# Gated cross-attention and feed-forward network with residuals on eight token blocks

A Trainium2 kernel in raw Bass, and a series of changes to it. Each change is traced through the code, then its result is given.

The kernel takes eight blocks of 256 tokens through a normalised, gated cross-attention with a residual, a gated first feed-forward layer, two hidden layers and a last product added back to `xs`. Block 0 goes through the attention in two halves of 128 tokens, in P[2] and P[5], while later blocks alternate between P[2] and P[3] through `side(b)`. The first layer's groups rotate over six PSUM banks, and each hidden layer is computed as seven block products whose sums alternate between `H[0]` and `H[1]`. The tensor engine multiplies, the scalar engine applies the activations and copies, the vector engine does statistics, gating and sums, and GpSimd computes inverse deviations and loads weights. Counting semaphores alone order the engines, and a plain fallback runs if the flag in `ft` is not zero.

## The inputs

The reference program's inputs, by name, type and shape:

~~~text
x: float32 [8, 256, 256]
ctx_1024: float32 [8, 120, 256]
L0_ffn_w1_w: float32 [1024, 256]
L0_ffn_w1_s: float32 [1024]
L0_ffn_w2_w: float32 [1024, 256]
L0_ffn_w2_s: float32 [1024]
L0_ffn_h1_w: float32 [1024, 1024]
L0_ffn_h1_s: float32 [1024]
L0_ffn_h2_w: float32 [1024, 1024]
L0_ffn_h2_s: float32 [1024]
L0_ffn_w3_w: float32 [256, 1024]
L0_ffn_w3_s: float32 [256]
~~~

## The kernel

This version passes the check below. Parts that the changes do not touch are left out, as marked.

~~~python
import concourse.bass as bass
from concourse import mybir
from contextlib import ExitStack
NB = 8
TB = 256
D = 256
S = 120
F = 1024
NT = 4
TT = 512
NC = 2
EPS = 1e-5
NP = 7
ORDER = {0: (0, 5, 1, 2, 3, 4, 6), 1: (0, 1, 2, 3, 4, 5, 6)}
FRESH = {0: (0, 1), 1: (0, 1, 5)}
BLOCK = {0: 0, 5: 1, 6: 3}
STORED = {2: 0, 3: 1, 4: 2, 1: 3}
FILLED = {(0, 0): 0, (0, 1): 28, (0, 2): 56, (1, 0): 72, (1, 1): 100, (1, 2): 128, (2, 0): 144}
ENTRIES = {(0, 0): 0, (0, 1): 7, (0, 2): 14, (1, 0): 15, (1, 1): 22, (1, 2): 29}
RING = 8
WRING = 3
SMALL = 1.0 / 32
GUARDS = 6
TURN = ((4, 5, 6, 7, 0, 1), (6, 7, 0, 1, 4, 5))
TURN0 = (6, 7, 0, 1, 4, 5)
FIRST = (0, 1, 4, 5)
SETS = ((6, 7, 0, 1), (2, 3, 4, 5))
SPIN = (18, 1, 1, 2)
def xattn_ffn(nc, x, ctx_tok, ctx_feat, w12, h1, h2, w3, cols, s3, out):
    f32, f32r, u16, i32 = mybir.dt.float32, mybir.dt.float32r, mybir.dt.uint16, mybir.dt.int32
    bf16, f16 = mybir.dt.bfloat16, mybir.dt.float16
    ALU, ACT = mybir.AluOpType, mybir.ActivationFunctionType
    AX = mybir.AxisListType
    ctx = ExitStack()
    with ctx:
        def sb(name, shape, dt, where=ctx):
            return where.enter_context(nc.sbuf_tensor(name, shape, dt))
        def sem(name):
            return ctx.enter_context(nc.semaphore(name))
# ... lines 40 to 44 left out
        fl = sb("fl", [128, 22 + GUARDS], f32)
        mag = sb("mag", [128, 24], f32)
        most = sb("most", [128, 3], f32)
        ft = sb("ft", [1, 2], f32)
        spare = sb("spare", [128, 2], f32)
        pad = sb("pad", [128, 256], bf16)
        early = ExitStack()
        with early:
            gw = {n: sb(f"g_{n}", sh, f32, early) for n, sh in
                  (("w1", [128, 2, F]), ("w2", [128, 2, F]), ("h1", [128, 4, 4, 512]), ("h2", [128, 4, 4, 512]),
                   ("w3", [128, 8, D]))}
            gx = sb("gx", [128, 2, D], f32, early)
            gct = sb("gct", [S, D], f32, early)
# ... lines 58 to 64 left out
            ghh = sb("ghh", [S, TB], f32, early)
            gX = sb("gX", [128, 2, TB], f32, early)
            gSL = sb("gSL", [128, TB], f32, early)
            gA = sb("gA", [128, 8, TB], f32, early)
            gB = sb("gB", [128, 8, TB], f32, early)
            gy = sb("gy", [128, 2, D], f32, early)
        xs = sb("xs", [128, 16, D], f32)
        H = [sb("H0", [128, 8, 2, TT], f32), sb("H1", [128, 8, 2, TT], f32)]
        TH = sb("TH", [128, RING, TT], f16)
        TL = sb("TL", [128, RING, TT], f32r)
        WR = [sb(f"WR{i}", [128, 4 * 512], f32r) for i in range(WRING)]
        WB = [sb(f"WB{i}", [128, 4 * 512], bf16) for i in range(WRING)]
        W12 = sb("W12", [128, 2, 2, 2, 512], f32r)
        X = sb("X", [128, 2, 2, 2, TT], f32r)
        SLY = sb("SLY", [128, 4, TT], f32)
        SL, Y = SLY[:, 0:2, :], SLY[:, 2:4, :]
# ... lines 81 to 89 left out
        wS = {n: nc.dram_tensor(f"blocks_{n}", [len(STORED), 128, 4, 512], bf16, kind="Internal").ap() for n in ("h1", "h2")}
        P = [ctx.enter_context(nc.psum_tensor(f"P{i}", [128, 512], f32)) for i in range(8)]
# ... lines 92 to 100 left out
        s_S = [sem(f"s_S{i}") for i in range(4)]
        s_w = [sem(f"s_w{i}") for i in range(WRING)]
        s_wb = [sem(f"s_wb{i}") for i in range(WRING)]
        s_conv, s_th = sem("s_conv"), sem("s_th")
        s_q, s_qa, s_most, s_gd = sem("s_q"), sem("s_qa"), sem("s_most"), sem("s_gd")
        s_chk = [sem(f"s_chk{i}") for i in range(4)]
        s_id, s_one, s_mh, s_eps, s_pad = sem("s_id"), sem("s_one"), sem("s_mh"), sem("s_eps"), sem("s_pad")
        s_st = [sem("s_st1"), sem("s_st2")]
        s_mv = [sem("s_mv1"), sem("s_mv2")]
        s_rs = [sem("s_rs1"), sem("s_rs2")]
        s_xn = [sem("s_xn1"), sem("s_xn2")]
        s_tr = [sem("s_tr1"), sem("s_tr2")]
        s_xt, s_gl, s_X0 = sem("s_xt"), sem("s_gl"), sem("s_X0")
        s_s, s_o = sem("s_s"), sem("s_o")
        e_mv, e_rs, e_xn, e_tr, e_xt, e_s = (sem(f"e_{n}") for n in ("mv", "rs", "xn", "tr", "xt", "s"))
        e_gl, e_h, e_o, e_x2, e_X0 = (sem(f"e_{n}") for n in ("gl", "h", "o", "x2", "X0"))
        s_h, s_x2, s_X1 = sem("s_h"), sem("s_x2"), sem("s_X1")
        s_mm1, s_sl, s_g = sem("s_mm1"), sem("s_sl"), sem("s_g")
        s_td, s_hi, s_lo, s_tf, s_pre = sem("s_td"), sem("s_hi"), sem("s_lo"), sem("s_tf"), sem("s_pre")
        s_p, s_sn, s_cd, s_ge = sem("s_p"), sem("s_sn"), sem("s_cd"), sem("s_ge")
        s_m4, s_y, s_y2, s_out = sem("s_m4"), sem("s_y"), sem("s_y2"), sem("s_out")
        s_ab, s_fl, s_fp, s_ft = sem("s_ab"), sem("s_fl"), sem("s_fp"), sem("s_ft")
# ... lines 123 to 126 left out
        x_v = x.rearrange("(b p j) d -> b p j d", j=2, p=128)
        out_v = out.rearrange("(b p j) d -> b p j d", j=2, p=128)
        def side(b):
            return P[2 + b % 2]
        def piece(j):
            return P[(2, 5)[j]]
        def half_done(eng, j, early, n, late):
            if j == 0:
                eng.wait_ge(early, n)
            else:
                eng.wait_ge(late, 1)
        def gate_no(t, m, p=1):
            return 8 * p + m if t == 0 else 8 + 8 * t + m
        def bank1(t, i, p=1):
            return P[(TURN0 if (t, p) == (0, 0) else TURN[t % 2])[i % 6]]
        def tokens1(t, p):
            return slice(p * TB, (p + 1) * TB) if t == 0 else slice(0, TT)
        LOWER_FIRST = {(0, 2), (0, 4)} | {(1, p) for p in (0, 2, 4, 6)}
        def nth(L, s):
            return ORDER[L].index(s)
        def fill(c, L, s, kk):
            return FILLED[c, L] + 4 * nth(L, s) + kk
        def fill4(c, half, k):
            return FILLED[c, 2] + 8 * (1 - half) + k
        def source(c, L):
            return H[(c + L) % 2]
        def target(c, L):
            return H[(c + L + 1) % 2]
        def layer_no(c, L):
            return 2 * c + L
        def bank(c, L, s, m):
            if L == 0 and s in (0, 5):
                return P[FIRST[m]]
            return P[SETS[(s + L) % 2][m]]
        def entry(c, L, s):
            return ENTRIES[c, L] + nth(L, s)
# ... lines 163 to 167 left out
        def consumed(eng, t, i, p=1):
            eng.wait_ge((s_sl, s_g)[i % 2], gate_no(t, i // 2, p) + 1)
        def consumed_last(eng, t, n):
            consumed(eng, t, max(i for i in range(16) if TURN[t % 2][i % 6] == n))
        KEPT = {0: 0, 1: 4, 2: 8}
        ADDED = {(0, 0): 0, (0, 1): 8, (1, 0): 20, (1, 1): 28}
        TOTAL = {(0, 1): 0, (1, 1): 4, (0, 0): 8}
        def kept(eng, c, L, s, m):
            eng.wait_ge(s_sn, 12 * layer_no(c, L) + KEPT[s] + m + 1)
        def added(eng, c, L, blk, m):
            eng.wait_ge(s_cd, ADDED[c, L] + TOTAL[blk] + m + 1)
        MADE = 1
        def weights_in(eng, r):
            if r == MADE:
                eng.wait_ge(s_conv, 2)
            else:
                eng.wait_ge(s_w[r % WRING], 16 * (r // WRING + (0 if r % WRING == MADE else 1)))
        def upper_weights_in(eng, r):
            eng.wait_ge(s_wb[r % WRING], 16 * (r // WRING + 1))
        GELU = ({(0, 0): 0, (0, 1): 4, (1, 1): 8, (1, 0): 12}, {(0, 1): 0, (1, 1): 4, (0, 0): 8, (1, 0): 12})
        def gelu_done(eng, c, L, k, half):
            eng.wait_ge(s_ge, 16 * (2 * c + L) + GELU[L][k // 4, half] + k % 4 + 1)
# ... lines 190 to 194 left out
        PLAIN = {0: (0, 0), 3: (1, 1), 5: (1, 0)}
        SUMS = {1: ((0, 1), (0, 0), (0, 0), 0), 2: ((1, 1), (0, 0), (0, 0), 4), 6: ((1, 0), (0, 0), (0, 0), 8),
                4: ((1, 1), (0, 1), (0, 1), 12)}
        def tile(buf, block, kk):
            return buf[:, 4 * block[0] + kk, block[1], :]
        PAIRS = ((0, 0), (0, 1), (1, 1), (1, 0))
        def raw(p):
            L, a = PAIRS[p]
            return H[L][:, 4 * a:4 * a + 4, 1, :].bitcast(bf16)
        def raw_left(eng, p):
            eng.wait_ge(s_S[p], 16)
        def operand(c, L, s, kk):
            return tile(source(c, L), PLAIN[s] if s in PLAIN else SUMS[s][2], kk)
        TESTS = 22
        BESIDE = {(0, 0, 6): (0, 1), (0, 1, 0): (2,), (0, 1, 1): (3,), (0, 1, 2): (4,), (0, 1, 3): (5,),
# ... lines 210 to 213 left out
        def beside(c, L, s):
            return BESIDE.get((c, L, s), ())
# ... lines 216 to 239 left out
        def _(eng):
            def load_x(b):
                eng.dma_start(xs[:, 2 * b:2 * b + 2, :], x_v[b]).then_inc(s_x[b], 16)
            def load_cf(t):
                if t >= 2:
                    eng.wait_ge(s_s, 2 * (t - 1))
                eng.dma_start(cf[:, t % 2, :, :, :], ctx_feat[:, t, :, :, :]).then_inc(s_cf[t], 16)
            def load_ct(t):
                if t >= 2:
                    eng.wait_ge(s_o, 2 * (t - 1))
                eng.dma_start(ct[:, t % 2, :, :], ctx_tok[:, 2 * t:2 * t + 2, :]).then_inc(s_ct[t], 16)
# ... lines 251 to 315 left out
            with eng.If(v != 0):
                eng.wait_ge(s_out, 16 * (NB + 2))
                for v_, n in enumerate(("w1", "w2")):
                    for i in range(2):
# ... lines 320 to 322 left out
                for b in range(NB):
# ... lines 324 to 329 left out
                    eng.dma_start(out_v[b], gx[:, :, :]).then_inc(g_out, 16)
                eng.wait_ge(g_out, 16 * NB)
            eng.wait_ge(s_out, 16 * (NB + 2))
        @block.gpsimd
        def _(eng):
            eng.memset(mhalf[:, :], -0.5).then_inc(s_mh, 1)
            eng.memset(ident[:, :], 0.0).then_inc(s_id, 1)
            eng.wait_ge(s_id, 1)
            eng.affine_select(out=ident[:, :], in_=ident[:, :], compare_op=ALU.not_equal, fill=1.0,
# ... lines 339 to 341 left out
            def rstd(norm, b):
                eng.wait_ge(s_mv[norm], b + 1)
                eng.tensor_tensor(rs[:, norm, b % 4, :], mv[:, norm, b % 4, :, 1], mhalf[:, :], ALU.pow).then_inc(s_rs[norm], 1)
            def rstd_half(norm, j):
                half_done(eng, j, e_mv, norm + 1, s_mv[norm])
                eng.tensor_tensor(rs[:, norm, 0, j:j + 1], mv[:, norm, 0, j, 1:2], mhalf[:, 0:1],
                                  ALU.pow).then_inc(e_rs if j == 0 else s_rs[norm], 1)
            def load_w12(i):
                eng.dma_start(W12[:, i, :, :, :], w12[:, i, :, :, :]).then_inc(s_w12[i], 16)
            def place(r):
                return WR[r % WRING][:, :]
            def upper_place(r):
                return WB[r % WRING][:, :]
            def load_block(r, w, blk):
                if r >= WRING:
                    reuse(eng, r - WRING)
                eng.dma_start(place(r).rearrange("p (k o) -> p k o", k=4), w[:, :, blk, :]).then_inc(s_w[r % WRING], 16)
            def load_upper_block(r, w, blk):
                if r >= WRING:
                    reuse_upper(eng, r - WRING)
                eng.dma_start(upper_place(r).rearrange("p (k o) -> p k o", k=4), w[:, :, blk, :]).then_inc(s_wb[r % WRING], 16)
            def load_w(c, L, s):
                load_upper_block(entry(c, L, s), (h1, h2)[L], BLOCK[s])
                load_block(entry(c, L, s), (h1, h2)[L], BLOCK[s])
# ... lines 366 to 371 left out
            def load_raw(p):
                L, a = PAIRS[p]
                for k in range(2):
                    eng.dma_start(raw(p)[:, :, k * 512:(k + 1) * 512], (h1, h2)[L][:, 2 * a + k, :, :]).then_inc(s_raw[p], 16)
# ... lines 376 to 386 left out
            rstd_half(0, 0)
            rstd_half(0, 1)
            for i in range(2):
                load_w12(i)
            rstd(0, 1)
            eng.wait_ge(s_rs[0], 2)
            eng.tensor_scalar(xn[0][:, 1, 0, :], xs[:, 2, :], mv[:, 0, 1, 0, 0:1], rs[:, 0, 1, 0:1],
                              ALU.subtract, ALU.mult).then_inc(e_xn, 1)
            rstd_half(1, 0)
            rstd_half(1, 1)
            rstd(1, 1)
            load_upper_block(0, h1, BLOCK[0])
            rstd(0, 2)
            load_upper_block(MADE, h1, BLOCK[5])
# ... lines 401 to 440 left out
            with eng.If(v != 0):
                for b in range(NB):
                    for norm in range(2):
                        n = 2 * b + norm + 1
                        eng.wait_ge(g_mv, n)
                        eng.tensor_scalar(grs[:, :], gmv[:, :, 1], EPS, None, ALU.add).then_inc(g_ve, 1)
                        eng.wait_ge(g_ve, n)
                        eng.tensor_tensor(grs[:, :], grs[:, :], mhalf[:, :], ALU.pow).then_inc(g_rs, 1)
        @block.scalar
        def _(eng):
            def magnitude(i):
                eng.wait_ge(s_chk[i % 4], 16 * (i // 4 + 1))
                eng.activation(tested(i), tested(i), ACT.Abs).then_inc(s_ab, 1)
            def table(func):
                eng.activation(spare[:, :], mhalf[:, :], func)
            def copy_t(b):
                eng.wait_ge(s_tr[0], b + 1)
                if b >= 2:
                    eng.wait_ge(s_s, b - 1)
                eng.activation(xt[:, b % 2, :, :], side(b)[:, :].rearrange("p (c t) -> p c t", c=2),
                               ACT.Copy).then_inc(s_xt, 1)
            def act_s(b):
                eng.wait_ge(s_s, b + 1)
                if b >= 2:
                    eng.wait_ge(s_h, b - 1)
                eng.activation(gl[:, b % 2, :], side(b)[0:S, 0:TB], ACT.Gelu_apprx_tanh).then_inc(s_gl, 1)
            def first(b):
                t = b // 2
# ... lines 469 to 471 left out
                eng.activation(X[:, t % 2, 0, :, (b % 2) * TB:(b % 2 + 1) * TB],
                               side(b)[:, :].rearrange("p (c t) -> p c t", c=2), ACT.Copy).then_inc(s_X0, 1)
            def copy_half(j):
                half_done(eng, j, e_tr, 1, s_tr[0])
                eng.activation(xt[:, 0, :, j * 128:(j + 1) * 128], piece(j)[:, 0:TB].rearrange("p (c t) -> p c t", c=2),
                               ACT.Copy).then_inc(e_xt if j == 0 else s_xt, 1)
            def act_half(j):
                half_done(eng, j, e_s, 1, s_s)
                eng.activation(gl[:, 0, j * 128:(j + 1) * 128], piece(j)[0:S, 0:128],
                               ACT.Gelu_apprx_tanh).then_inc(e_gl if j == 0 else s_gl, 1)
            def first_half(j):
                half_done(eng, j, e_tr, 2, s_tr[1])
                eng.activation(X[:, 0, 0, :, j * 128:(j + 1) * 128], piece(j)[:, 0:TB].rearrange("p (c t) -> p c t", c=2),
                               ACT.Copy).then_inc(e_X0 if j == 0 else s_X0, 1)
            def silu(t, m, p=1):
                g = gate_no(t, m, p)
                eng.wait_ge(s_mm1, 2 * g + 1)
# ... lines 489 to 494 left out
            def hi(c, L, s, kk):
# ... lines 496 to 500 left out
                if f >= RING:
                    eng.wait_ge(s_th, f - RING + 1)
                    eng.wait_ge(s_lo, f - RING + 1)
                eng.activation(TH[:, f % RING, :], operand(c, L, s, kk), ACT.Copy).then_inc(s_hi, 1)
            def hi4(c, half, k):
                f = fill4(c, half, k)
                gelu_done(eng, c, 1, k, half)
                eng.wait_ge(s_th, f - RING + 1)
                eng.wait_ge(s_lo, f - RING + 1)
                eng.activation(TH[:, f % RING, :], target(c, 1)[:, k, half, :], ACT.Copy, scale=SMALL).then_inc(s_hi, 1)
            def make_rounded(half):
                eng.wait_ge(s_wb[MADE], 16)
                at = slice(half * 1024, (half + 1) * 1024)
                eng.activation(WR[MADE][:, at], WB[MADE][:, at], ACT.Copy).then_inc(s_conv, 1)
            def snap(c, L, s, m):
                to = ({0: (1, 0), 1: (1, 1), 2: (0, 1)}, {0: (0, 0), 1: (1, 0), 2: (0, 1)})[L][s]
                product_done(eng, c, L, s, m)
                if (c, L, s) in ((0, 0, 1), (0, 0, 2)):
                    raw_left(eng, s + 1)
                eng.activation(tile(target(c, L), to, m), bank(c, L, s, m)[:, :], ACT.Copy).then_inc(s_sn, 1)
            def put_back(c, m):
                consumed_last(eng, 2 * c + 1, SETS[0][m])
                eng.activation(bank(c, 0, 2, m)[:, :], tile(target(c, 0), (1, 0), m), ACT.Copy).then_inc(s_pre, 1)
            def gelu(c, L, blk, m):
                col = 16 + 8 * L + 4 * blk[0] + m
# ... lines 526 to 601 left out
            def layer1(t):
                for m in range(8 if t == 0 else 0):
                    silu(0, m, 0)
                    if m == 4:
                        first(1)
                    if m == 6:
                        copy_t(2)
                for m in range(8):
                    silu(t, m)
                    if t == 0 and m == 5:
                        copy_t(3)
                    if t == 2 and m in (3, 4):
                        copy_t(3 + m)
                    if t % 2 == 0 and m % 2 == 1:
                        hi(t // 2, 0, 0, m // 2)
                    if t % 2 == 1 and 3 <= m <= 6:
                        hi(t // 2, 0, 1, m - 3)
                    if (t, m) in BESIDE1:
                        magnitude(BESIDE1[t, m])
            table(ACT.Gelu_apprx_tanh)
            copy_half(0)
            copy_half(1)
            act_half(0)
            act_half(1)
            copy_t(1)
            act_s(1)
            first_half(0)
            first_half(1)
            table(ACT.Silu)
            eng.wait_ge(s_sc, 16)
            layer1(0)
            early_products(0)
            layer1(1)
            late_products(0)
            for c in range(NC):
# ... lines 637 to 657 left out
                    early_products(1)
                    layer1(3)
                    late_products(1)
            eng.wait_ge(s_ft, 1)
            v = eng.value_load(ft[0:1, 0:1].bitcast(i32))
            with eng.If(v != 0):
                for b in range(NB):
                    eng.wait_ge(g_tr, 2 * b + 1)
                    eng.activation(gxt[:, :, :], P[0][:, :].rearrange("p (c t) -> p c t", c=2), ACT.Copy).then_inc(g_xt, 1)
                    eng.wait_ge(g_s, b + 1)
                    eng.activation(ggl[:, :], P[1][0:S, 0:TB], ACT.Gelu_apprx_tanh).then_inc(g_gl, 1)
                    eng.wait_ge(g_tr, 2 * b + 2)
                    eng.activation(gX[:, :, :], P[0][:, :].rearrange("p (c t) -> p c t", c=2), ACT.Copy).then_inc(g_xt, 1)
                    for m in range(8):
                        eng.wait_ge(g_m, 24 * b + m + 1)
                        eng.activation(gSL[:, :], P[3][:, 0:TB], ACT.Silu, scale=sc[:, m:m + 1]).then_inc(g_sl, 1)
                    for n, (dst, done) in enumerate(((gB, g_B), (gA, g_C))):
                        for m in range(8):
                            eng.wait_ge(g_m, 24 * b + 8 + 8 * n + m + 1)
                            col = 16 + 8 * n + m
                            eng.activation(dst[:, m, :], P[3][:, 0:TB], ACT.Gelu, scale=sc[:, col:col + 1]).then_inc(done, 1)
        @block.vector
        def _(eng):
            def stats(norm, b):
                spread(norm, b)
                gather(norm, b)
            def spread(norm, b):
                if norm == 0:
                    eng.wait_ge(s_x[b], 16)
                for j in range(2):
                    eng.bn_stats(st[:, norm, b % 4, j, 0:6], xs[:, 2 * b + j, :]).then_inc(s_st[norm], 1)
            def gather(norm, b):
                eng.wait_ge(s_st[norm], 2 * b + 2)
                for j in range(2):
                    last = eng.bn_aggr(mv[:, norm, b % 4, j, :], st[:, norm, b % 4, j, :])
                last.then_inc(s_mv[norm], 1)
            def scale(norm, b):
                if b >= 2:
                    eng.wait_ge(s_tr[norm], b - 1)
                eng.wait_ge(s_mv[norm], b + 1)
                eng.wait_ge(s_rs[norm], b + 1)
                for j in range(1 if (norm, b) == (0, 1) else 0, 2):
                    eng.tensor_scalar(xn[norm][:, b % 2, j, :], xs[:, 2 * b + j, :], mv[:, norm, b % 4, j, 0:1],
                                      rs[:, norm, b % 4, j:j + 1], ALU.subtract, ALU.mult).then_inc(s_xn[norm], 1)
            def stats_half(j):
                eng.wait_ge(s_x0[j], 16)
                eng.bn_stats(st[:, 0, 0, j, 0:6], xs[:, j, :]).then_inc(s_st[0], 1)
                eng.wait_ge(s_st[0], j + 1)
                eng.bn_aggr(mv[:, 0, 0, j, :], st[:, 0, 0, j, :]).then_inc(e_mv if j == 0 else s_mv[0], 1)
            def spread_half(j):
                half_done(eng, j, e_x2, 1, s_x2)
                eng.bn_stats(st[:, 1, 0, j, 0:6], xs[:, j, :]).then_inc(s_st[1], 1)
            def gather_half(j):
                eng.wait_ge(s_st[1], j + 1)
                eng.bn_aggr(mv[:, 1, 0, j, :], st[:, 1, 0, j, :]).then_inc(e_mv if j == 0 else s_mv[1], 1)
            def scale_half(norm, j):
                half_done(eng, j, e_mv, norm + 1, s_mv[norm])
                half_done(eng, j, e_rs, norm + 1, s_rs[norm])
                eng.tensor_scalar(xn[norm][:, 0, j, :], xs[:, j, :], mv[:, norm, 0, j, 0:1], rs[:, norm, 0, j:j + 1],
                                  ALU.subtract, ALU.mult).then_inc(s_xn[norm], 1)
            def gate_half(j):
                half_done(eng, j, e_gl, 1, s_gl)
                at = slice(j * 128, (j + 1) * 128)
                eng.tensor_tensor(hh[:, 0, at], piece(j)[0:S, 0:128], gl[:, 0, at],
                                  ALU.mult).then_inc(e_h if j == 0 else s_h, 1)
            def add_half(j):
                half_done(eng, j, e_o, 1, s_o)
                done = e_x2 if j == 0 else s_x2
                eng.tensor_tensor(xs[:, j, :], piece(j)[:, 0:D], xs[:, j, :], ALU.add).then_inc(done, 1)
            def second_half(j):
                half_done(eng, j, e_X0, 1, s_X0)
                at = slice(j * 128, (j + 1) * 128)
                last = eng.tensor_tensor(X[:, 0, 1, :, at], piece(j)[:, 0:TB].rearrange("p (c t) -> p c t", c=2),
                                         X[:, 0, 0, :, at].bitcast(f32), ALU.subtract)
                if j == 1:
                    last.then_inc(s_X1, 1)
            def gate(b):
                eng.wait_ge(s_gl, b + 1)
                if b >= 2:
                    eng.wait_ge(s_o, b - 1)
                eng.tensor_tensor(hh[:, b % 2, :], side(b)[0:S, 0:TB], gl[:, b % 2, :], ALU.mult).then_inc(s_h, 1)
            def resid(b):
                add_in(b)
                stats(1, b)
            def add_in(b):
                eng.wait_ge(s_o, b + 1)
                r = xs[:, 2 * b:2 * b + 2, :]
                eng.tensor_tensor(r, side(b)[:, :].rearrange("p (j d) -> p j d", j=2), r, ALU.add).then_inc(s_x2, 1)
                eng.wait_ge(s_x2, b + 1)
            def second(b):
                t = b // 2
                eng.wait_ge(s_X0, b + 1)
                at = slice((b % 2) * TB, (b % 2 + 1) * TB)
                eng.tensor_tensor(X[:, t % 2, 1, :, at], side(b)[:, :].rearrange("p (c t) -> p c t", c=2),
                                  X[:, t % 2, 0, :, at].bitcast(f32), ALU.subtract).then_inc(s_X1, 1)
            def both(t, m, p=1):
                g = gate_no(t, m, p)
# ... lines 755 to 759 left out
                eng.scalar_tensor_tensor(out=source(t // 2, 0)[:, m, t % 2, at], in0=bank1(t, 2 * m + 1, p)[:, at],
                                         scalar=sc[:, 8 + m:9 + m], in1=SL[:, g % 2, at],
                                         op0=ALU.mult, op1=ALU.mult).then_inc(s_g, 1)
            def add(c, L, s, kk):
                one, two, to, at = SUMS[s]
                src = source(c, L)
# ... lines 766 to 776 left out
                if s == 4:
                    eng.wait_ge(s_td, n + kk + 1)
                eng.tensor_tensor(tile(src, to, kk), tile(src, one, kk), tile(src, two, kk), ALU.subtract).then_inc(s_td, 1)
            def lo(c, L, s, kk):
                f = fill(c, L, s, kk)
# ... lines 782 to 784 left out
                eng.tensor_tensor(TL[:, f % RING, :], operand(c, L, s, kk), TH[:, f % RING, :],
                                  ALU.subtract).then_inc(s_lo, 1)
            def lo4(c, half, k):
                f = fill4(c, half, k)
                eng.wait_ge(s_hi, f + 1)
                eng.wait_ge(s_tf, f - RING + 1)
                eng.scalar_tensor_tensor(out=TL[:, f % RING, :], in0=target(c, 1)[:, k, half, :], scalar=SMALL,
                                         in1=TH[:, f % RING, :], op0=ALU.mult, op1=ALU.subtract).then_inc(s_lo, 1)
            def guard():
                eng.tensor_tensor(mag[:, 0:8], sc[:, 0:8], sc[:, 8:16], ALU.mult).then_inc(s_q, 1)
                eng.scalar_tensor_tensor(out=mag[:, 8:24], in0=sc[:, 16:32], scalar=-1.0, in1=sc[:, 16:32],
                                         op0=ALU.mult, op1=ALU.max).then_inc(s_qa, 1)
                eng.wait_ge(s_q, 1)
                eng.scalar_tensor_tensor(out=mag[:, 0:8], in0=mag[:, 0:8], scalar=-1.0, in1=mag[:, 0:8],
                                         op0=ALU.mult, op1=ALU.max).then_inc(s_qa, 1)
                eng.wait_ge(s_qa, 2)
                eng.tensor_reduce(most[:, :], mag[:, :].rearrange("p (v m) -> p v m", v=3), AX.X, ALU.max).then_inc(s_most, 1)
                eng.wait_ge(s_most, 1)
                for at, (low, high) in ((slice(0, 1), (2.0 ** -20, 2.0 ** -8)), (slice(1, 3), (2.0 ** -12, 0.06))):
                    n = TESTS + 2 * at.start
                    eng.tensor_scalar(fl[:, n:n + at.stop - at.start], most[:, at], high, None, ALU.is_gt).then_inc(s_gd, 1)
                    n = n + at.stop - at.start
                    eng.tensor_scalar(fl[:, n:n + at.stop - at.start], most[:, at], low, None, ALU.is_lt).then_inc(s_gd, 1)
            def total(c, L, blk, m):
                to = tile(target(c, L), blk, m)
# ... lines 810 to 812 left out
                kept(eng, c, L, {(0, 1): 2, (1, 1): 1, (0, 0): 0}[blk], m)
                eng.tensor_tensor(to, bank(c, L, s, m)[:, :], other, ALU.add).then_inc(s_cd, 1)
            def test(i):
                eng.wait_ge(s_ab, i + 1)
# ... lines 817 to 908 left out
            def combine(p):
                r = raw(p)
                eng.wait_ge(s_raw[p], 32)
                eng.tensor_tensor(r[:, 3, :], r[:, 2, :], r[:, 3, :], ALU.add).then_inc(s_comb, 1)
                eng.tensor_tensor(r[:, 2, :], r[:, 0, :], r[:, 2, :], ALU.subtract).then_inc(s_comb, 1)
                eng.wait_ge(s_comb, 4 * p + 1)
                eng.tensor_tensor(r[:, 0, :], r[:, 3, :], r[:, 0, :], ALU.subtract).then_inc(s_comb, 1)
                eng.wait_ge(s_comb, 4 * p + 3)
                eng.tensor_tensor(r[:, 1, :], r[:, 1, :], r[:, 0, :], ALU.subtract).then_inc(s_comb, 1)
            def last(c, half, q):
                t = 2 * c + half
# ... lines 920 to 930 left out
                eng.scalar_tensor_tensor(out=y, in0=p[:, :].rearrange("p (j d) -> p j d", j=2), scalar=1.0 / SMALL,
                                         in1=s3b[:, :].rearrange("p (j d) -> p j d", j=1).broadcast_to([128, 2, D]),
                                         op0=ALU.mult, op1=ALU.mult).then_inc(s_y, 1)
                eng.wait_ge(s_y, n + 1)
                r = xs[:, 4 * t + 2 * q:4 * t + 2 * q + 2, :]
                eng.tensor_tensor(r, y, r, ALU.add).then_inc(s_y2, 1)
            def final(j):
                eng.wait_ge(s_m4, 3 + j + 1)
                at = slice((j % 2) * D, (j % 2 + 1) * D)
                eng.scalar_tensor_tensor(out=Y[:, j // 2, at], in0=P[(SETS[0] + SETS[1])[2 + j]][:, 0:D], scalar=1.0 / SMALL,
                                         in1=s3b[:, :], op0=ALU.mult, op1=ALU.mult).then_inc(s_y, 1)
                eng.wait_ge(s_y, 6 + j + 1)
                eng.tensor_tensor(xs[:, 8 + j, :], Y[:, j // 2, at], xs[:, 8 + j, :], ALU.add).then_inc(s_y2, 1)
            def layer1(t):
                for m in range(8 if t == 0 else 0):
                    both(0, m, 0)
                    if m == 0:
                        stats(0, 2)
                    if m == 1:
                        scale(1, 1)
                    if m == 2:
                        scale(0, 2)
                    if m == 4:
                        second(1)
                    if m == 7:
                        stats(0, 3)
                for m in range(8):
                    both(t, m)
                    if t == 0 and m == 1:
                        scale(0, 3)
                    if t == 2 and m < 2:
                        scale(0, 6 + m)
                    if t % 2 == 1 and 2 <= m <= 5:
                        add(t // 2, 0, 1, m - 2)
                    if t % 2 == 1 and m >= 4:
                        lo(t // 2, 0, 1, m - 4)
                    if t % 2 == 0 and m in (3, 5, 7):
                        lo(t // 2, 0, 0, m // 2 - 1)
                    if (t, m) in BESIDE1:
                        test(BESIDE1[t, m])
                if t % 2 == 0:
                    lo(t // 2, 0, 0, 3)
            eng.memset(pad[:, :], 0.0).then_inc(s_pad, 1)
            eng.memset(st[:, :, :, :, 6:8], 0.0).then_inc(s_eps, 1)
            eng.memset(st[:, :, :, :, 8:9], D * EPS).then_inc(s_eps, 1)
            eng.wait_ge(s_eps, 2)
            stats_half(0)
            stats_half(1)
            scale_half(0, 0)
            scale_half(0, 1)
            spread(0, 1)
            gather(0, 1)
            gate_half(0)
            scale(0, 1)
            gate_half(1)
            add_half(0)
            spread_half(0)
            add_half(1)
            gather_half(0)
            spread_half(1)
            gather_half(1)
            scale_half(1, 0)
            scale_half(1, 1)
            gate(1)
# ... lines 995 to 1034 left out
                    eng.tensor_reduce(ft[0:1, 0:1], P[SETS[1][3]][0:1, 0:TESTS + GUARDS], AX.X, ALU.max).then_inc(s_ft, 1)
                    for j in range(4):
                        final(j)
            eng.wait_ge(s_ft, 1)
            v = eng.value_load(ft[0:1, 0:1].bitcast(i32))
            with eng.If(v != 0):
                for b in range(NB):
                    eng.wait_ge(g_in, 48 * (b + 1))
                    for norm in range(2):
                        n = 2 * b + norm
                        if norm:
                            eng.wait_ge(g_o, b + 1)
                            eng.tensor_tensor(gx[:, :, :], P[2][:, :].rearrange("p (j d) -> p j d", j=2), gx[:, :, :], ALU.add).then_inc(g_x2, 1)
                            eng.wait_ge(g_x2, b + 1)
                        for j in range(2):
                            eng.bn_stats(gst[:, j, :], gx[:, j, :]).then_inc(g_st, 1)
                        eng.wait_ge(g_st, 2 * n + 2)
                        for j in range(2):
                            agg = eng.bn_aggr(gmv[:, j, :], gst[:, j, :])
                        agg.then_inc(g_mv, 1)
                        eng.wait_ge(g_mv, n + 1)
                        eng.wait_ge(g_rs, n + 1)
                        for j in range(2):
                            eng.tensor_scalar(gxn[:, j, :], gx[:, j, :], gmv[:, j, 0:1], grs[:, j:j + 1],
                                              ALU.subtract, ALU.mult).then_inc(g_xn, 1)
                        if norm == 0:
                            eng.wait_ge(g_gl, b + 1)
                            eng.tensor_tensor(ghh[:, :], P[1][0:S, 0:TB], ggl[:, :], ALU.mult).then_inc(g_h, 1)
                    for m in range(8):
                        eng.wait_ge(g_sl, 8 * b + m + 1)
                        eng.scalar_tensor_tensor(out=gA[:, m, :], in0=P[4][:, 0:TB], scalar=sc[:, 8 + m:9 + m], in1=gSL[:, :],
                                                 op0=ALU.mult, op1=ALU.mult).then_inc(g_A, 1)
                    eng.wait_ge(g_m3, b + 1)
                    for j in range(2):
                        eng.tensor_tensor(gy[:, j, :], P[5][:, j * D:(j + 1) * D], s3b[:, :], ALU.mult).then_inc(g_y, 1)
                    eng.wait_ge(g_y, 2 * b + 2)
                    eng.tensor_tensor(gx[:, :, :], gy[:, :, :], gx[:, :, :], ALU.add).then_inc(g_y2, 1)
        @block.tensor
        def _(eng):
            def turn(norm, b):
                if norm == 0 and b >= 2:
                    eng.wait_ge(s_X1, b - 1)
                if norm == 0 and b in (4, 5):
                    gelu_done(eng, 0, 1, b, 0)
                for j in range(2):
                    if (norm, b, j) == (0, 1, 0):
                        eng.wait_ge(e_xn, 1)
                    else:
                        eng.wait_ge(s_xn[norm], 2 * b + j + (0 if norm == 0 and b >= 1 else 1))
                    for c in range(2):
                        out_ = eng.transpose(side(b)[:, c * TB + j * 128:c * TB + (j + 1) * 128],
                                             xn[norm][:, b % 2, j, c * 128:(c + 1) * 128], ident[:, :])
                out_.then_inc(s_tr[norm], 1)
# ... lines 1088 to 1094 left out
            def weigh(b):
                eng.wait_ge(s_ct[b // 2], 16)
                eng.wait_ge(s_h, b + 1)
                for j in range(2):
                    out_ = eng.matmul(side(b)[:, j * D:(j + 1) * D], hh[:, b % 2, j * 128:(j + 1) * 128],
                                      ct[0:S, (b // 2) % 2, b % 2, :], start=True, stop=True)
                out_.then_inc(s_o, 1)
            def first_free(t, i, p=1):
                c = t // 2
                if i >= 6:
                    consumed(eng, t, i - 6, p)
                elif (t, p) == (0, 1):
                    consumed(eng, 0, 10 + i, 0)
                elif t % 2 == 1:
                    if i < 2:
                        consumed(eng, t - 1, 14 + i)
                    else:
                        gelu_done(eng, c, 0, i - 2, 0)
                elif t == 2:
                    if i < 2:
                        gelu_done(eng, 0, 1, 6 + i, 0)
                    else:
                        eng.wait_ge(s_y, i - 1)
            def group(t, i, p=1):
                m, v = divmod(i, 2)
                at = tokens1(t, p)
                for k in range(2):
                    for h in range(2):
                        w = W12[:, m // 4, v, k, (m % 4) * 128:(m % 4 + 1) * 128]
                        out_ = eng.matmul(bank1(t, i, p)[:, at], w, X[:, t % 2, h, k, at],
                                          start=(k == 0 and h == 0), stop=(k == 1 and h == 1))
                return out_
# ... lines 1127 to 1213 left out
            def out_bank(c, half, j):
                if (c, half) == (1, 0):
                    return P[(SETS[0] + SETS[1])[2 + j]][:, 0:D]
                return P[SETS[0][2 * (1 - half) + j // 2]][:, (j % 2) * D:(j % 2 + 1) * D]
# ... lines 1218 to 1248 left out
            def spin(n):
                for _ in range(n):
                    eng.matmul(P[0][:, 0:256], pad[:, 0:128], pad[:, :], start=True, stop=True)
            def attend(t, i):
                if (t, i) == (0, 2):
                    score(2)
                if (t, i) == (0, 8):
                    turn(0, 3)
                if (t, i) == (0, 14):
                    score(3)
                if t == 2 and i in (6, 8):
                    turn(0, 3 + i // 2)
                if t == 2 and i in (12, 14):
                    score(i // 2)
# ... lines 1263 to 1275 left out
            def layer1(t):
                if t == 0:
                    eng.wait_ge(s_X1, 1)
                    for i in range(16):
                        if i % 8 == 0:
                            eng.wait_ge(s_w12[i // 8], 16)
                        if i >= 6:
                            consumed(eng, 0, i - 6, 0)
                        group(0, i, 0).then_inc(s_mm1, 1)
                        if i == 9:
                            turn(1, 1)
                        if i == 12:
                            turn(0, 2)
                eng.wait_ge(s_X1, 2 * t + 2)
                for i in range(16):
                    first_free(t, i)
                    group(t, i).then_inc(s_mm1, 1)
                    attend(t, i)
            def turn_half(norm, j):
                eng.wait_ge(s_xn[norm], j + 1)
                for c in range(2):
                    out_ = eng.transpose(piece(j)[:, c * 128:(c + 1) * 128], xn[norm][:, 0, j, c * 128:(c + 1) * 128], ident[:, :])
                out_.then_inc(e_tr if j == 0 else s_tr[norm], 1)
            def score_half(j):
                eng.wait_ge(e_cf, 16)
                half_done(eng, j, e_xt, 1, s_xt)
                for c in range(2):
                    out_ = eng.matmul(piece(j)[0:S, 0:128], cf[:, 0, 0, c, :], xt[:, 0, c, j * 128:(j + 1) * 128],
                                      start=(c == 0), stop=(c == 1))
                out_.then_inc(e_s if j == 0 else s_s, 1)
            def weigh_half(j):
                eng.wait_ge(e_ct, 16)
                half_done(eng, j, e_h, 1, s_h)
                eng.matmul(piece(j)[:, 0:D], hh[:, 0, j * 128:(j + 1) * 128], ct[0:S, 0, 0, :],
                           start=True, stop=True).then_inc(e_o if j == 0 else s_o, 1)
            eng.wait_ge(s_pad, 1)
            spin(SPIN[0])
            eng.wait_ge(s_id, 2)
            turn_half(0, 0)
            turn_half(0, 1)
            score_half(0)
            score_half(1)
            spin(SPIN[1])
            weigh_half(0)
            spin(SPIN[2])
# ... lines 1321 to 1327 left out
            for c in range(NC):
# ... lines 1329 to 1336 left out
                for half in (1, 0):
                    if (c, half) == (1, 0):
# ... lines 1339 to 1344 left out
                        eng.wait_ge(s_gd, 4)
                        eng.matmul(P[SETS[1][3]][0:1, 0:TESTS + GUARDS], ones[:, :], fl[:, :], start=True, stop=True).then_inc(s_fp, 1)
                        for j in range(4):
                            for k in range(4, 8):
# ... lines 1349 to 1408 left out
_INS = ["x", "ctx_tok", "ctx_feat", "w12", "h1", "h2", "w3", "cols", "s3"]
def kernel(x, ctx_1024, L0_ffn_w1_w, L0_ffn_w1_s, L0_ffn_w2_w, L0_ffn_w2_s, L0_ffn_h1_w, L0_ffn_h1_s,
# ... lines 1411 to 1414 left out
    def by_input(w):
        w = np.asarray(w)
        return w.T.reshape(-1, 128, w.shape[0]).transpose(1, 0, 2)
    def by_block(w):
        w = np.asarray(w).T.reshape(2, 4, 128, 2, 512)
        return w.transpose(2, 1, 3, 0, 4).reshape(128, 4, 4, 512)
# ... lines 1421 to 1434 left out
    for name in _INS:
        a = np.ascontiguousarray(arrays[name])
        given[f"in_{name}"] = a
        args.append(nc.dram_tensor(f"in_{name}", a.shape, mybir.dt.from_np(a.dtype), kind="ExternalInput").ap())
    args.append(nc.dram_tensor("out", (NB * TB, D), mybir.dt.float32, kind="ExternalOutput").ap())
# ... lines 1440 to 1443 left out
~~~

## The check

Each version is built for the chip and then run in the instruction-level simulator with its race detector on. The run must end, and the outputs must be finite and agree with the reference within bounds. A version can fail by a data race (a PSUM bank conflict among them), a semaphore race, a deadlock, NaN or inf, wrong values, a read of memory that it has not written, or a refusal by the build. The simulator fills memory that was never written with NaN and refuses most reads of bytes that still belong to an earlier tile.

## Change 1, to the kernel above

~~~diff
--- before.py
+++ after.py
@@ -48,6 +48,7 @@
         ft = sb("ft", [1, 2], f32)
         spare = sb("spare", [128, 2], f32)
         pad = sb("pad", [128, 256], bf16)
+        nm = sb("nm", [128, 1], f32)
         early = ExitStack()
         with early:
             gw = {n: sb(f"g_{n}", sh, f32, early) for n, sh in
@@ -104,6 +105,7 @@
         s_conv, s_th = sem("s_conv"), sem("s_th")
         s_q, s_qa, s_most, s_gd = sem("s_q"), sem("s_qa"), sem("s_most"), sem("s_gd")
         s_chk = [sem(f"s_chk{i}") for i in range(4)]
+        s_nm, s_keep = sem("s_nm"), [sem("s_keep0"), sem("s_keep1")]
         s_id, s_one, s_mh, s_eps, s_pad = sem("s_id"), sem("s_one"), sem("s_mh"), sem("s_eps"), sem("s_pad")
         s_st = [sem("s_st1"), sem("s_st2")]
         s_mv = [sem("s_mv1"), sem("s_mv2")]
@@ -130,6 +132,8 @@
             return P[2 + b % 2]
         def piece(j):
             return P[(2, 5)[j]]
+        def carried(j):
+            return P[(1, 4)[j]][:, 0:D]
         def half_done(eng, j, early, n, late):
             if j == 0:
                 eng.wait_ge(early, n)
@@ -390,8 +394,9 @@
                 load_w12(i)
             rstd(0, 1)
             eng.wait_ge(s_rs[0], 2)
-            eng.tensor_scalar(xn[0][:, 1, 0, :], xs[:, 2, :], mv[:, 0, 1, 0, 0:1], rs[:, 0, 1, 0:1],
-                              ALU.subtract, ALU.mult).then_inc(e_xn, 1)
+            eng.wait_ge(s_nm, 1)
+            eng.tensor_scalar(xn[0][:, 1, 0, :], xs[:, 2, :], nm[:, 0:1], rs[:, 0, 1, 0:1],
+                              ALU.add, ALU.mult).then_inc(e_xn, 1)
             rstd_half(1, 0)
             rstd_half(1, 1)
             rstd(1, 1)
@@ -479,6 +484,9 @@
                 half_done(eng, j, e_s, 1, s_s)
                 eng.activation(gl[:, 0, j * 128:(j + 1) * 128], piece(j)[0:S, 0:128],
                                ACT.Gelu_apprx_tanh).then_inc(e_gl if j == 0 else s_gl, 1)
+            def keep_half(j):
+                eng.wait_ge(s_xn[1], j + 1)
+                eng.activation(xs[:, j, :], carried(j), ACT.Copy).then_inc(s_keep[j], 1)
             def first_half(j):
                 half_done(eng, j, e_tr, 2, s_tr[1])
                 eng.activation(X[:, 0, 0, :, j * 128:(j + 1) * 128], piece(j)[:, 0:TB].rearrange("p (c t) -> p c t", c=2),
@@ -624,9 +632,11 @@
             act_half(0)
             act_half(1)
             copy_t(1)
+            keep_half(0)
             act_s(1)
             first_half(0)
             first_half(1)
+            keep_half(1)
             table(ACT.Silu)
             eng.wait_ge(s_sc, 16)
             layer1(0)
@@ -705,25 +715,21 @@
                 eng.wait_ge(s_st[0], j + 1)
                 eng.bn_aggr(mv[:, 0, 0, j, :], st[:, 0, 0, j, :]).then_inc(e_mv if j == 0 else s_mv[0], 1)
             def spread_half(j):
-                half_done(eng, j, e_x2, 1, s_x2)
-                eng.bn_stats(st[:, 1, 0, j, 0:6], xs[:, j, :]).then_inc(s_st[1], 1)
+                half_done(eng, j, e_o, 1, s_o)
+                eng.bn_stats(st[:, 1, 0, j, 0:6], carried(j)).then_inc(s_st[1], 1)
             def gather_half(j):
                 eng.wait_ge(s_st[1], j + 1)
                 eng.bn_aggr(mv[:, 1, 0, j, :], st[:, 1, 0, j, :]).then_inc(e_mv if j == 0 else s_mv[1], 1)
             def scale_half(norm, j):
                 half_done(eng, j, e_mv, norm + 1, s_mv[norm])
                 half_done(eng, j, e_rs, norm + 1, s_rs[norm])
-                eng.tensor_scalar(xn[norm][:, 0, j, :], xs[:, j, :], mv[:, norm, 0, j, 0:1], rs[:, norm, 0, j:j + 1],
+                eng.tensor_scalar(xn[norm][:, 0, j, :], carried(j) if norm else xs[:, j, :], mv[:, norm, 0, j, 0:1], rs[:, norm, 0, j:j + 1],
                                   ALU.subtract, ALU.mult).then_inc(s_xn[norm], 1)
             def gate_half(j):
                 half_done(eng, j, e_gl, 1, s_gl)
                 at = slice(j * 128, (j + 1) * 128)
                 eng.tensor_tensor(hh[:, 0, at], piece(j)[0:S, 0:128], gl[:, 0, at],
                                   ALU.mult).then_inc(e_h if j == 0 else s_h, 1)
-            def add_half(j):
-                half_done(eng, j, e_o, 1, s_o)
-                done = e_x2 if j == 0 else s_x2
-                eng.tensor_tensor(xs[:, j, :], piece(j)[:, 0:D], xs[:, j, :], ALU.add).then_inc(done, 1)
             def second_half(j):
                 half_done(eng, j, e_X0, 1, s_X0)
                 at = slice(j * 128, (j + 1) * 128)
@@ -743,7 +749,7 @@
                 eng.wait_ge(s_o, b + 1)
                 r = xs[:, 2 * b:2 * b + 2, :]
                 eng.tensor_tensor(r, side(b)[:, :].rearrange("p (j d) -> p j d", j=2), r, ALU.add).then_inc(s_x2, 1)
-                eng.wait_ge(s_x2, b + 1)
+                eng.wait_ge(s_x2, b)
             def second(b):
                 t = b // 2
                 eng.wait_ge(s_X0, b + 1)
@@ -980,12 +986,12 @@
             scale_half(0, 1)
             spread(0, 1)
             gather(0, 1)
+            eng.wait_ge(s_mv[0], 2)
+            eng.tensor_scalar(nm[:, 0:1], mv[:, 0, 1, 0, 0:1], -1.0, None, ALU.mult).then_inc(s_nm, 1)
             gate_half(0)
             scale(0, 1)
             gate_half(1)
-            add_half(0)
             spread_half(0)
-            add_half(1)
             gather_half(0)
             spread_half(1)
             gather_half(1)
@@ -1281,6 +1287,10 @@
                             eng.wait_ge(s_w12[i // 8], 16)
                         if i >= 6:
                             consumed(eng, 0, i - 6, 0)
+                        if i == 3:
+                            eng.wait_ge(s_keep[0], 1)
+                        if i == 4:
+                            eng.wait_ge(s_keep[1], 1)
                         group(0, i, 0).then_inc(s_mm1, 1)
                         if i == 9:
                             turn(1, 1)
@@ -1291,6 +1301,9 @@
                     first_free(t, i)
                     group(t, i).then_inc(s_mm1, 1)
                     attend(t, i)
+            def carry_half(j):
+                eng.wait_ge(s_x0[j], 16)
+                eng.matmul(carried(j), ident[:, :], xs[:, j, :], start=True, stop=False)
             def turn_half(norm, j):
                 eng.wait_ge(s_xn[norm], j + 1)
                 for c in range(2):
@@ -1306,11 +1319,13 @@
             def weigh_half(j):
                 eng.wait_ge(e_ct, 16)
                 half_done(eng, j, e_h, 1, s_h)
-                eng.matmul(piece(j)[:, 0:D], hh[:, 0, j * 128:(j + 1) * 128], ct[0:S, 0, 0, :],
-                           start=True, stop=True).then_inc(e_o if j == 0 else s_o, 1)
+                eng.matmul(carried(j), hh[:, 0, j * 128:(j + 1) * 128], ct[0:S, 0, 0, :],
+                           start=False, stop=True).then_inc(e_o if j == 0 else s_o, 1)
             eng.wait_ge(s_pad, 1)
             spin(SPIN[0])
             eng.wait_ge(s_id, 2)
+            carry_half(0)
+            carry_half(1)
             turn_half(0, 0)
             turn_half(0, 1)
             score_half(0)
~~~

The change sums the first block's residual in P[1] and P[4] through carry_half and weigh_half, normalises from there, copies it to xs in keep_half, and feeds GpSimd a negated mean nm. Two things are to be checked: whether carried(j) stays intact from carry_half until keep_half has read it, and whether add_in's wait for b on s_x2 covers its own add.

`carry_half(j)` writes x into 128 partitions and 256 columns of P[1] or P[4] with `start=True`. `weigh_half(j)` then writes the same region with `start=False`, and the Trainium skill's PSUM page says such a matmul adds where the bits are set. Meanwhile `spin` writes P[0], the halves use P[2] and P[5], and `side(1)` is P[3]. The vector engine reads `carried(j)` in `spread_half` behind `e_o` or `s_o`, then in `scale_half(1, j)`, which raises `s_xn[1]` to j + 1. `keep_half(j)` waits for that count. `TURN0` first reaches P[1] at i == 3 and P[4] at i == 4, and these groups wait for `s_keep[0]` and `s_keep[1]`. The sums stay intact until copied.

`add_half(1)` gave `s_x2` its first increment and is gone; `keep_half` raises `s_keep` instead. Block 0 takes the halves, so `add_in(1)` makes the count 1 and `add_in(b)` makes it b. `eng.wait_ge(s_x2, b)` therefore needs all b increments, its own included.

For `nm`, `s_mv[0]` reaches 2 with `gather(0, 1)`, and GpSimd waits for `s_nm`.

Verdict: it passes the check.

Result: the version passed the check.

## Change 2, on top of change 1

This one passes the check and is taken as given; a later change starts from it.

~~~diff
--- before.py
+++ after.py
@@ -115,7 +115,7 @@
         s_xt, s_gl, s_X0 = sem("s_xt"), sem("s_gl"), sem("s_X0")
         s_s, s_o = sem("s_s"), sem("s_o")
         e_mv, e_rs, e_xn, e_tr, e_xt, e_s = (sem(f"e_{n}") for n in ("mv", "rs", "xn", "tr", "xt", "s"))
-        e_gl, e_h, e_o, e_x2, e_X0 = (sem(f"e_{n}") for n in ("gl", "h", "o", "x2", "X0"))
+        e_gl, e_h, e_o, e_X0 = (sem(f"e_{n}") for n in ("gl", "h", "o", "X0"))
         s_h, s_x2, s_X1 = sem("s_h"), sem("s_x2"), sem("s_X1")
         s_mm1, s_sl, s_g = sem("s_mm1"), sem("s_sl"), sem("s_g")
         s_td, s_hi, s_lo, s_tf, s_pre = sem("s_td"), sem("s_hi"), sem("s_lo"), sem("s_tf"), sem("s_pre")
~~~

## Change 3, to the kernel above

~~~diff
--- before.py
+++ after.py
@@ -68,6 +68,7 @@
             gA = sb("gA", [128, 8, TB], f32, early)
             gB = sb("gB", [128, 8, TB], f32, early)
             gy = sb("gy", [128, 2, D], f32, early)
+            gz = sb("gz", [128, 1], f32, early)
         xs = sb("xs", [128, 16, D], f32)
         H = [sb("H0", [128, 8, 2, TT], f32), sb("H1", [128, 8, 2, TT], f32)]
         TH = sb("TH", [128, RING, TT], f16)
@@ -661,7 +662,7 @@
             eng.wait_ge(s_ft, 1)
             v = eng.value_load(ft[0:1, 0:1].bitcast(i32))
             with eng.If(v != 0):
-                for b in range(NB):
+                with eng.Fori(0, NB) as b:
                     eng.wait_ge(g_tr, 2 * b + 1)
                     eng.activation(gxt[:, :, :], P[0][:, :].rearrange("p (c t) -> p c t", c=2), ACT.Copy).then_inc(g_xt, 1)
                     eng.wait_ge(g_s, b + 1)
@@ -1038,7 +1039,7 @@
             eng.wait_ge(s_ft, 1)
             v = eng.value_load(ft[0:1, 0:1].bitcast(i32))
             with eng.If(v != 0):
-                for b in range(NB):
+                with eng.Fori(0, NB) as b:
                     eng.wait_ge(g_in, 48 * (b + 1))
                     for norm in range(2):
                         n = 2 * b + norm
@@ -1049,6 +1050,7 @@
                         for j in range(2):
                             eng.bn_stats(gst[:, j, :], gx[:, j, :]).then_inc(g_st, 1)
                         eng.wait_ge(g_st, 2 * n + 2)
+                        eng.memset(gz[:, :], 0.0)
                         for j in range(2):
                             agg = eng.bn_aggr(gmv[:, j, :], gst[:, j, :])
                         agg.then_inc(g_mv, 1)
~~~

The change turns the fallback loops over b on the scalar and vector engines into Fori loops and adds a memset of a new buffer gz before bn_aggr. Two things are to be checked: whether every wait threshold computed from b takes its unrolled value in each pass, and whether the bytes of gz are free whenever the memset writes them.

Neither loop body indexes a buffer with b; it stands only in wait thresholds. Those are linear, such as `2 * b + 1`, `24 * b + m + 1`, `48 * (b + 1)` and `2 * n + 2` with `n = 2 * b + norm`, while m and norm stay Python values. `Fori(0, NB)` steps b from 0 to 7. Each pass makes the increments of one unrolled trip, for instance 4 on `g_st` and 2 on `g_mv`, and no line in the bodies resets a count. Every threshold thus takes its unrolled value, and the other engines see the same totals.

`gz` is allocated while `early` is open, so it shares no bytes with `gy` or the other fallback buffers. Main buffers such as `WR[1]` may reuse its bytes. The DMA queue's fallback branch opens with `eng.wait_ge(s_out, 16 * (NB + 2))`, behind all ten output transfers, and the memset follows `bn_stats` on `gx`, which needs data loaded by that fallback. Nothing reads `gz`. `bn_aggr` follows the memset in a strict FIFO queue, and `eng.wait_ge(g_mv, n + 1)` precedes the next memset.

Verdict: it passes the check.

Result: the version passed the check.

## Change 4, on top of change 2

~~~diff
--- before.py
+++ after.py
@@ -1319,13 +1319,11 @@
             def weigh_half(j):
                 eng.wait_ge(e_ct, 16)
                 half_done(eng, j, e_h, 1, s_h)
-                eng.matmul(carried(j), hh[:, 0, j * 128:(j + 1) * 128], ct[0:S, 0, 0, :],
-                           start=False, stop=True).then_inc(e_o if j == 0 else s_o, 1)
+                eng.matmul(piece(j)[:, 0:D], hh[:, 0, j * 128:(j + 1) * 128], ct[0:S, 0, 0, :],
+                           start=True, stop=True).then_inc(e_o if j == 0 else s_o, 1)
             eng.wait_ge(s_pad, 1)
             spin(SPIN[0])
             eng.wait_ge(s_id, 2)
-            carry_half(0)
-            carry_half(1)
             turn_half(0, 0)
             turn_half(0, 1)
             score_half(0)
~~~

The change makes weigh_half write piece(j) with start=True and removes both carry_half calls, leaving spread_half, scale_half and keep_half as they were. Two things are to be checked: whether carried(j) has been written when spread_half reads it, and whether the sum of x and the attention output reaches xs[:, j, :] through keep_half.

`carried(j)` is P[1] or P[4], columns 0 to 255. In the version it starts from, its writers ahead of the first layer are `carry_half(j)` and `weigh_half(j)`. Now `carry_half` is never called, and `weigh_half(j)` writes `piece(j)`, which is P[2] or P[5]. The other early writers miss the two banks as well: `spin` writes P[0], `turn_half` and `score_half` write `piece(j)`, and block 1 uses P[3]. The groups at i == 3 and i == 4 that do write P[1] and P[4] wait for `s_keep`, and so come after the readers.

`weigh_half(0)` still raises `e_o` to 1, so `spread_half(0)` passes its wait and runs `bn_stats` on `carried(0)`. P[1] has had no write at all, and the simulator refuses the read; a chip would hand over whatever earlier work left there.

The second place fails too. `keep_half(j)` would copy the same unwritten bank over `xs[:, j, :]`, and the attention output in `piece(j)` is added to nothing. That comes later, since `keep_half(0)` waits for `scale_half(1, 0)`, which stands behind `spread_half(0)` on the vector queue.

Verdict: it reads memory that it has not written, or goes out of bounds.

Result: the version read memory that it had not written, or went out of bounds.

~~~text
RuntimeError: Attempt to read data for psum tensor P1 (id: 2) accessed memory that's uninitialized
~~~
